# A change to a kernel

A Trainium2 kernel in Tile. Each change is traced through the code before it is run; then its result is given, and at the end why.

## The inputs

From the reference program:

~~~python
kernel_name = 'mk_adaln_d2_jaxref_r8_fb59f9'
~~~

The reference program's inputs, by name, type and shape:

~~~text
L0_attn_x: float32 [32, 256, 128]
L0_attn_w_dk: float32 [128, 128]
L0_attn_b_dk: float32 [128]
L0_attn_w_dv: float32 [128, 128]
L0_attn_b_dv: float32 [128]
L0_attn_w_uk: float32 [128, 128]
L0_attn_b_uk: float32 [128]
L0_attn_w_uv: float32 [128, 128]
L0_attn_b_uv: float32 [128]
L0_attn_w_o: float32 [128, 128]
L0_attn_b_o: float32 [128]
L0_ffn_gate_w: float32 [128, 8]
L0_ffn_w1: float32 [8, 128, 512]
L0_ffn_w2: float32 [8, 512, 128]
L0_ffn_w3: float32 [8, 128, 512]
L0_c: float32 [32, 128]
L0_wmod: float32 [128, 768]
L1_attn_in_proj_w: float32 [512, 128]
L1_attn_out_proj_w: float32 [128, 256]
L1_attn_conv_w_f: float32 [256, 4]
L1_attn_conv_b_f: float32 [256]
L1_attn_x_proj_w_f: float32 [40, 256]
L1_attn_dt_w_f: float32 [256, 8]
L1_attn_dt_b_f: float32 [256]
L1_attn_A_log_f: float32 [256, 16]
L1_attn_D_f: float32 [256]
L1_attn_conv_w_b: float32 [256, 4]
L1_attn_conv_b_b: float32 [256]
L1_attn_x_proj_w_b: float32 [40, 256]
L1_attn_dt_w_b: float32 [256, 8]
L1_attn_dt_b_b: float32 [256]
L1_attn_A_log_b: float32 [256, 16]
L1_attn_D_b: float32 [256]
L1_attn_ln1_g: float32 [128]
L1_attn_ln1_b: float32 [128]
L1_attn_ln_g: float32 [128]
L1_attn_ln_b: float32 [128]
L1_attn_kan_coef: float32 [2, 128, 128, 8]
L1_ffn_gate_w: float32 [128, 8]
L1_ffn_gate_b: float32 [8]
L1_ffn_w1: float32 [8, 128, 512]
L1_ffn_b1: float32 [8, 512]
L1_ffn_w2: float32 [8, 512, 128]
L1_ffn_b2: float32 [8, 128]
L1_c: float32 [32, 128]
L1_wmod: float32 [128, 768]
~~~

## The kernel

This version passes the check below. Parts that the changes do not touch are left out, as marked.

~~~python
# ... lines 1 to 3 stand in the diff
import concourse.bacc as bacc
import concourse.bass as bass
import concourse.tile as tile
from concourse import mybir
from concourse.bass_utils import run_bass_kernel_spmd
from concourse.masks import make_identity, make_upper_triangular
F32 = mybir.dt.float32
U32 = mybir.dt.uint32
AF = mybir.ActivationFunctionType
ALU = mybir.AluOpType
AX = mybir.AxisListType
PSUM = bass.MemoryType.PSUM
DRAM = bass.MemoryType.DRAM
P = 128
D = 128
T = 256
H = 16
DH = 8
HP = 32
E = 8
FF = 512
# ... lines 25 to 32 stand in the diff
DS = 16
DTR = 8
DC = 4
CG = P // DS
RG = 32
NQ = RG // CG
GRID = 8
MOD = 6 * D
SA, CA, GA, SB, CB, GB = range(6)
ROUND = 12582912.0
BIG = 1.0e30
MANUAL = {mybir.EngineType.PE, mybir.EngineType.Activation, mybir.EngineType.DVE, mybir.EngineType.Pool}
TURN = 6.283185
COLS = {}
for _name, _n in (
    ("b_dk", 1), ("b_dv", 1),
    ("conv_b", 2 * NB), ("D", 2 * NB), ("A_log", 2 * NB * DS),
    ("ln1_g", 1), ("ln1_b", 1), ("ln_g", 1), ("ln_b", 1), ("b1", E * NF),
):
    _at = sum(n for _, n in COLS.values())
    COLS[_name] = (_at, _n)
NCOLS = sum(n for _, n in COLS.values())
def body(ctx: ExitStack, tc: tile.TileContext, a: dict, out: bass.AP):
    nc = tc.nc
    n_b = a["x"].shape[0]
    n_t = n_b * T // P
    n_p = n_b // 2
    def pool(stack, name, bufs=1, space=None):
        return stack.enter_context(tc.tile_pool(name=name, bufs=bufs, **({"space": space} if space else {})))
    const = pool(ctx, "const")
    res = pool(ctx, "res")
    scratch = pool(ctx, "scratch", space=DRAM)
    ident = const.tile([P, P], F32, tag="ident", name="ident")
# ... lines 66 to 72 left out
    def col(name, i=0, n=1):
        at = COLS[name][0] + i
        return cols[:, at : at + n]
    iota_e = const.tile([P, E], F32, tag="iota_e", name="iota_e")
    nc.gpsimd.iota(iota_e[:], pattern=[[1, E]], base=0, channel_multiplier=0, allow_small_or_imprecise_dtypes=True)
    xs = []
# ... lines 79 to 83 left out
    mods = []
    with ExitStack() as st:
        mp = pool(st, "modp", 2)
        mps = pool(st, "modps", 2, PSUM)
        for layer in range(2):
# ... lines 89 to 94 left out
            mod = mp.tile([n_b, MOD], F32, tag="mod", name="mod")
            for half in range(2):
                ps = mps.tile([n_b, MOD // 2], F32, tag="ps", name="ps")
                cut = slice(half * MOD // 2, (half + 1) * MOD // 2)
                nc.tensor.matmul(ps[:], sc[:], wmod[:, cut], start=True, stop=True)
                nc.vector.tensor_copy(mod[:, cut], ps[:])
            for which in (CA, CB):
                cut = mod[:, which * D : (which + 1) * D]
                nc.vector.tensor_scalar(cut, cut, 1.0, None, ALU.add)
            for which in (GA, GB):
                cut = mod[:, which * D : (which + 1) * D]
# ... lines 106 to 109 left out
                nc.scalar.activation(size[:], cut, AF.Abs)
                nc.vector.tensor_scalar(size[:], size[:], 0.25, None, ALU.max)
                nc.vector.tensor_tensor(cut, sign[:], size[:], ALU.mult)
            mod_d = scratch.tile([n_b, MOD], F32, tag=f"mod{layer}", name=f"mod{layer}")
            nc.sync.dma_start(mod_d[:], mod[:])
            mods.append(mod_d)
    def norm(sp, to, src, eps, n=4):
        st6 = sp.tile([P, n, 6], F32, tag="st6", name="st6")
        mv = sp.tile([P, n, 2], F32, tag="mv", name="mv")
        for t in range(n):
            nc.vector.bn_stats(st6[:, t, :], src[:, t, :])
            nc.vector.bn_aggr(mv[:, t, :], st6[:, t, :])
        rstd = sp.tile([P, n], F32, tag="rstd", name="rstd")
        nc.vector.tensor_scalar(rstd[:], mv[:, :, 1], eps, None, ALU.add)
        nc.gpsimd.tensor_tensor(rstd[:], rstd[:], mhalf[:, :n], ALU.pow)
        for t in range(n):
            nc.vector.tensor_scalar(
                to[:, t, :], src[:, t, :], mv[:, t, 0:1], rstd[:, t : t + 1], ALU.subtract, ALU.mult
            )
    def per_row(mod, which, n):
        v = mod[:, :, which * D : (which + 1) * D]
        return v.unsqueeze(2).to_broadcast([P, n, 2, D])
    def tiles(t, n):
        return t.rearrange("p (b t) d -> p b t d", b=n)
# ... lines 134 to 139 stand in the diff
        sp = pool(st, "a_sp", 2)
        ap1 = pool(st, "a_1", 1)
        pp = pool(st, "a_p", 3)
        ps_s = pool(st, "a_pss", 3, PSUM)
        ps_m = pool(st, "a_psm", 2, PSUM)
        wdk, wdv, wuk, wuv, wo = (wa.tile([P, D], F32, tag=n, name=n) for n in ("wdk", "wdv", "wuk", "wuv", "wo"))
        for t, n in ((wdk, "w_dk"), (wdv, "w_dv"), (wuk, "w_uk"), (wuv, "w_uv"), (wo, "w_o")):
            nc.sync.dma_start(t[:], a[n])
        rows = wa.tile([P, 3, D], F32, tag="rows", name="rows")
        nc.sync.dma_start(rows[:].rearrange("p a d -> p (a d)"), a["rows"].partition_broadcast(P))
# ... lines 150 to 154 left out
        for i in range(2):
# ... lines 156 to 160 left out
            padded.append(three)
        cosB = cosT[:].unsqueeze(2).to_broadcast([P, 4, H, DH])
        half = DH // 2
# ... lines 164 to 174 left out
        def heads_transposed(to, pad, bb):
            ps = ps_s.tile([P, 2, 2 * T], F32, tag="s", name="s")
            for g in range(4):
                for t in range(2):
                    src = pad[:, 2 * bb + t, 4 * g : 4 * g + 4, :]
                    at = (g % 2) * T + t * P
                    nc.tensor.transpose(ps[:, g // 2, at : at + P], src.rearrange("p h d -> p (h d)"), ident[:])
            nc.scalar.copy(to[:].rearrange("p g t -> p (g t)"), ps[:].rearrange("p i t -> p (i t)"))
        def prepared(p):
            q_pad, k_pad, v_pad = padded[p % 2]
            mod = sp.tile([P, 2, 3 * D], F32, tag="mod", name="mod")
# ... lines 186 to 194 left out
            hT = sp.tile([P, 512], F32, tag="hT", name="hT")
# ... lines 196 to 199 left out
            for wd, wu, bias, row, which in ((wdk, wuk, "b_dk", 0, "k"), (wdv, wuv, "b_dv", 1, "v")):
# ... lines 201 to 212 left out
                if which == "k":
                    kk = ap1.tile([P, 4, D], F32, tag="kk", name="kk")
# ... lines 215 to 234 left out
        def maxima(b):
# ... lines 236 to 242 left out
            for g in range(4):
                for jp in range(2):
                    sc = unit(jp, g, qT, kT)
                    at = 4 * g + 2 * jp
# ... lines 247 to 258 left out
        def attended(b):
# ... lines 260 to 264 left out
            for g in range(4):
                exs = []
                for jp in range(2):
                    sc = unit(jp, g, kT, qmT)
                    ex = pp.tile([P, 2, 2, T], F32, tag="ex", name="ex")
# ... lines 270 to 284 left out
            for t in range(2):
# ... lines 286 to 291 left out
                nc.vector.tensor_tensor(
                    ao[:, t, :].rearrange("p (h d) -> p h d", d=DH),
                    by_head[:, :, 0:DH],
                    inv[:].unsqueeze(2).to_broadcast([P, H, DH]),
                    ALU.mult,
                )
            yield
            ps = ps_m.tile([P, 512], F32, tag="m", name="m")
            transposed(ps, ao, 2)
            aoT = sp.tile([P, T], F32, tag="aoT", name="aoT")
            nc.scalar.copy(aoT[:], ps[:, :T])
            ps = ps_m.tile([P, 512], F32, tag="m", name="m")
# ... lines 304 to 308 left out
            nc.vector.tensor_tensor(
                y[:],
                ps[:, : 2 * D].rearrange("p (t d) -> p t d", t=2),
                rows[:, 2, :].unsqueeze(1).to_broadcast([P, 2, D]),
                ALU.add,
            )
            ga = ready[b][:, bb, GA * D : (GA + 1) * D].unsqueeze(1).to_broadcast([P, 2, D])
# ... lines 316 to 583 stand in the diff
    with ExitStack() as st:
        wc = pool(st, "wc")
        sp = pool(st, "c_sp", 2)
        one = pool(st, "c_one", 1)
        big = pool(st, "c_big", 6)
        ps_a = pool(st, "c_psa", 1, PSUM)
        ps_u = pool(st, "c_psu", 2, PSUM)
        ps_y = pool(st, "c_psy", 1, PSUM)
        ps_m = pool(st, "c_psm", 1, PSUM)
        y_bank = ps_y.tile([P, 2, T], F32, tag="y", name="y")
        m_bank = ps_m.tile([P, 2, T], F32, tag="m", name="m")
        turns = iter(range(10**6))
# ... lines 596 to 600 left out
        nc.sync.dma_start(taps[:].rearrange("p d n c k -> p (d n c k)"), a["conv_rows"].partition_broadcast(P))
        for d in range(2):
            for n in range(NB):
                nc.gpsimd.tensor_tensor(
                    taps[:, d, n],
                    taps[:, d, n],
                    in_w[:, n * P : (n + 1) * P].unsqueeze(1).to_broadcast([P, DC, P]),
# ... lines 608 to 640 left out
            nc.vector.tensor_scalar(skip[:, i, :], ident[:], col("D", i), None, ALU.mult)
        das = []
        for d in range(2):
            das.append([wc.tile([P, 2, 2, T], F32, tag=f"da{d}{i}", name=f"da{d}{i}") for i in range(3)])
# ... lines 645 to 658 left out
        def vector_of(mod, i):
            return mod[:, i * D : (i + 1) * D].unsqueeze(1).to_broadcast([P, 2, D])
        def row_of(b):
            return xs[b // 2][:, 2 * (b % 2) : 2 * (b % 2) + 2, :]
        def normed(to, src, eps):
            st6 = sp.tile([P, 2, 6], F32, tag="st6", name="st6", bufs=3)
            mv = sp.tile([P, 2, 2], F32, tag="mv", name="mv", bufs=4)
# ... lines 666 to 669 left out
            yield
            rstd = sp.tile([P, 2], F32, tag="rstd", name="rstd", bufs=4)
            off = sp.tile([P, 2], F32, tag="off", name="off", bufs=4)
# ... lines 673 to 675 left out
            nc.gpsimd.tensor_scalar(off[:], off[:], -1.0, None, ALU.mult)
            yield
            for t in range(2):
                nc.scalar.activation(
                    to[:, t, :], src[:, t, :], AF.Identity, scale=rstd[:, t : t + 1], bias=off[:, t : t + 1]
                )
            yield
# ... lines 683 to 690 stand in the diff
            nc.gpsimd.tensor_tensor(h[:], h[:], vector_of(mod, CA), ALU.mult)
            nc.gpsimd.tensor_tensor(h[:], h[:], vector_of(mod, SA), ALU.add)
            yield
            o = one.tile([P, 2, D], F32, tag="o", name="o")
            yield from normed(o, h, 1e-12)
            ps = half_bank()
            transposed(ps, o, 2)
            oT = one.tile([P, T], F32, tag="oT", name="oT")
            nc.scalar.activation(oT[:], ps[:], AF.Identity, scale=col("ln1_g"), bias=col("ln1_b"))
            yield
            sz = sp.tile([P, NB, T], F32, tag="sz", name="sz", bufs=3)
            for n in range(NB):
                ps = half_bank()
                at = DI + n * P
                nc.tensor.matmul(ps[:], in_w[:, at : at + P], oT[:], start=True, stop=True)
                nc.scalar.copy(sz[:, n, :], ps[:])
            yield
            xc = sp.tile([P, 2, NB, T], F32, tag="xc", name="xc")
            for d in range(2):
                for n in range(NB):
                    ps = half_bank()
                    for c in range(DC - 1, -1, -1):
                        s = DC - 1 - c
                        to = ps[:, s:T] if d == 0 else ps[:, 0 : T - s]
                        of = oT[:, 0 : T - s] if d == 0 else oT[:, s:T]
# ... lines 716 to 723 left out
            bc = sp.tile([P, 2, 2, T], F32, tag="bc", name="bc")
            for d in range(2):
                for i in range(2):
                    ps = half_bank()
                    for n in range(NB):
                        nc.tensor.matmul(
# ... lines 730 to 734 left out
                            skip_group_check=True,
# ... lines 736 to 739 left out
            for d in range(2):
                ps = half_bank()
                for n in range(NB):
                    nc.tensor.matmul(
# ... lines 744 to 748 left out
                        skip_group_check=True,
                    )
                nc.scalar.copy(xd[0:DTR, d, :], ps[:DTR, :])
            yield
            dt = sp.tile([P, 2, NB, T], F32, tag="dt", name="dt")
            u = sp.tile([P, 2, NB, T], F32, tag="u", name="u")
            for d in range(2):
                for n in range(NB):
                    ps = half_bank()
                    nc.tensor.matmul(ps[:], dt_w[:, d, n * P : (n + 1) * P], xd[:, d, :], start=True, stop=True)
                    nc.scalar.activation(u[:, d, n, :], ps[:], AF.Abs)
                    nc.scalar.activation(dt[:, d, n, :], ps[:], AF.Relu)
                yield
            nc.scalar.activation(u[:], u[:], AF.Exp, scale=-1.0)
            nc.scalar.activation(u[:], u[:], AF.Ln, bias=1.0)
            yield
            nc.gpsimd.tensor_tensor(dt[:], dt[:], u[:], ALU.add)
# ... lines 766 to 772 stand in the diff
            nc.sync.dma_start(mod[:], mods[1][b, GA * D : (CB + 1) * D].partition_broadcast(P))
            ps = half_bank()
            for t in range(2):
                for i in range(2 * NB):
                    nc.tensor.matmul(
                        ps[:, t * D : (t + 1) * D],
# ... lines 779 to 782 left out
                        skip_group_check=True,
                    )
            om = one.tile([P, 2, D], F32, tag="om", name="om")
            nc.scalar.copy(om[:].rearrange("p t d -> p (t d)"), ps[:])
            yield
            yield from normed(om, om, 1e-12)
# ... lines 789 to 791 left out
            nc.scalar.activation(w[:], ps[:], AF.Identity, scale=turn[:, 0:1], bias=turn[:, 1:2])
            yield
            r = one.tile([P, GRID, T], F32, tag="r", name="r")
            m = one.tile([P, GRID, T], F32, tag="mag", name="mag")
            halves = [slice(i * GRID // 2, (i + 1) * GRID // 2) for i in range(2)]
# ... lines 797 to 811 left out
            for k in range(0, GRID, 2):
                ps = half_bank()
                for t in range(2):
                    for i in (k, k + 1):
                        for j, of in enumerate((m, r)):
                            nc.tensor.matmul(
# ... lines 818 to 822 left out
                                skip_group_check=True,
# ... lines 824 to 890 left out
        def scanned(k):
            e = live[k]
            step = 1 if e.d == 0 else -1
            e.hs = big.tile([P, 4, T], F32, tag="hs", name="hs")
# ... lines 895 to 906 left out
        def gathered(k):
# ... lines 908 to 910 left out
            if k % PER_Y == 0:
                nc.tensor.matmul(
# ... lines 913 to 917 left out
                    skip_group_check=True,
                )
            for i in range(4):
                for of in pair:
                    j, r, p, q = of.groups[i]
                    nc.tensor.matmul(
# ... lines 924 to 928 left out
                        skip_group_check=True,
# ... lines 930 to 932 left out
        def gate_y(i):
            b, at = divmod(i, 2 * NB)
# ... lines 935 to 938 left out
            if at == 2 * NB - 1:
                streams.append(back(b, ready.pop(b)[0], gated.pop(b)))
        with tc.manual_schedule(engines=MANUAL):
            started = 0
            for g in range(-3 - FRONT, n_u + 3 * UNITS):
                while started < n_b and g >= UNITS * started - 3 - FRONT:
                    streams.append(front(started))
# ... lines 946 to 956 left out
                    by_c(g)
                if g % 4 == 2 and 0 <= g - 6 < n_u:
                    gate_y((g - 6) // PER_Y)
                streams[:] = [s for s in streams if next(s, s) is not s]
                if g > n_u + 8 and not streams:
                    break
# ... lines 963 to 968 stand in the diff
        ps_h = pool(st, "d_psh", 2, PSUM)
        w1 = wd.tile([P, E, FF], F32, tag="w1", name="w1")
        nc.sync.dma_start(w1[:], a["w1_1"].rearrange("e d f -> d e f"))
        w2 = wd.tile([P, E, NF, D], F32, tag="w2", name="w2")
        nc.sync.dma_start(w2[:], a["w2_1"].rearrange("e (c f) d -> f e c d", f=P))
        b2 = wd.tile([P, E, D], F32, tag="b2", name="b2")
        nc.sync.dma_start(
            b2[:].rearrange("p e d -> p (e d)"), a["b2"].rearrange("e d -> (e d)").partition_broadcast(P)
        )
        gate_b = wd.tile([P, E], F32, tag="gate_b", name="gate_b")
        nc.sync.dma_start(gate_b[:], a["gate_b1"].partition_broadcast(P))
        iota_s = wd.tile([P, SLOTS], F32, tag="iota_s", name="iota_s")
        nc.gpsimd.iota(
            iota_s[:], pattern=[[1, SLOTS]], base=0, channel_multiplier=0, allow_small_or_imprecise_dtypes=True
        )
        pr = wide(rt)
        nc.vector.tensor_tensor(pr[:], lg[:], gate_b[:].unsqueeze(1).to_broadcast([P, n_t, E]), ALU.add)
        top = thin(rt)
        nc.vector.tensor_reduce(top[:], pr[:], AX.X, ALU.max)
        nc.vector.tensor_tensor(pr[:], pr[:], over_e(top[:], n_t), ALU.subtract)
        nc.scalar.activation(pr[:], pr[:], AF.Exp)
        tot = thin(rt)
        nc.vector.tensor_reduce(tot[:], pr[:], AX.X, ALU.add)
        nc.vector.reciprocal(tot[:], tot[:])
        nc.vector.tensor_tensor(pr[:], pr[:], over_e(tot[:], n_t), ALU.mult)
        gate, hot = first_max(rt, pr)
        run, _, ps = running(rt, ps_m, hot, n_t)
# ... lines 996 to 1053 left out
            ob = sp.tile([CAP, D], F32, tag="ob", name="ob")
# ... lines 1055 to 1059 left out
            gb = sp.tile([P, D], F32, tag="gb", name="gb")
# ... lines 1061 to 1064 left out
                got = sp.tile([P, D], F32, tag="got", name="got")
# ... lines 1066 to 1080 left out
    parts = {
        "b_dk": along(w("L0_attn_b_dk")),
        "b_dv": along(w("L0_attn_b_dv")),
        "ln1_g": along(w("L1_attn_ln1_g")),
        "ln1_b": along(w("L1_attn_ln1_b")),
        "ln_g": along(w("L1_attn_ln_g")),
# ... lines 1087 to 1090 left out
        parts[n] = along(*(w(f"L1_attn_{n}_{d}") for d in both))
# ... lines 1092 to 1165 left out
~~~

## The check

Each version is built for the chip and then run in the instruction-level simulator with its race detector on. The run must end, and the outputs must be finite and agree with the reference within bounds. A version can fail by a data race, a semaphore race, a deadlock, NaN or inf, wrong values, a read of memory that it has not written, or a refusal by the build. The simulator fills memory that was never written with NaN and refuses most reads of bytes that still belong to an earlier tile. Tile gives a tile its slot at its first write; tiles of one tag take their slots in the order in which the code first writes them, while other ready work may be reordered; a deadlock over slots is found when the kernel is built.

## Change 1, to the kernel above

~~~diff
--- before.py
+++ after.py
@@ -1,3 +1,4 @@
+import itertools
 import math
 from contextlib import ExitStack
 import numpy as np
@@ -25,8 +26,10 @@
 NF = FF // P
 CAP = 80
 SLOTS = E * CAP
-CH = 16
-BLOCKS = 2 * CH + E - 1
+CHUNKS = 7 * (4,) + (2, 2)
+BR = 2 * P
+WID = D + 2
+WBUF = 3
 ROW = 2 * FF + NF * D
 DI = 256
 NB = DI // P
@@ -134,6 +137,177 @@
     def transposed(ps, src, n):
         for t in range(n):
             nc.tensor.transpose(ps[:, t * P : (t + 1) * P], src[:, t, :], ident[:])
+    names, named = itertools.count(), ""
+    def over_e(v, n):
+        return v.unsqueeze(2).to_broadcast([P, n, E])
+    def restart(prefix):
+        nonlocal names, named
+        names, named = itertools.count(), prefix
+    def wide(pl, n=n_t):
+        k = f"{named}w{next(names)}"
+        return pl.tile([P, n, E], F32, tag=k, name=k)
+    def thin(pl, n=n_t):
+        k = f"{named}t{next(names)}"
+        return pl.tile([P, n], F32, tag=k, name=k)
+    def first_max(pl, v, n=n_t):
+        m = thin(pl, n)
+        nc.vector.tensor_reduce(m[:], v[:], AX.X, ALU.max)
+        eq = wide(pl, n)
+        nc.vector.tensor_tensor(eq[:], v[:], over_e(m[:], n), ALU.is_equal)
+        at = wide(pl, n)
+        nc.vector.tensor_scalar(at[:], eq[:], -float(E), float(E), ALU.mult, ALU.add)
+        nc.vector.tensor_tensor(at[:], at[:], iota_e[:].unsqueeze(1).to_broadcast([P, n, E]), ALU.add)
+        first = thin(pl, n)
+        nc.vector.tensor_reduce(first[:], at[:], AX.X, ALU.min)
+        nc.vector.tensor_tensor(eq[:], at[:], over_e(first[:], n), ALU.is_equal)
+        return m, eq
+    upper = const.tile([P, P], F32, tag="upper", name="upper")
+    make_upper_triangular(nc, upper[:])
+    ones = const.tile([P, P], F32, tag="ones", name="ones")
+    nc.gpsimd.memset(ones[:], 1.0)
+    def running(pl, ps_m, hot, n):
+        flat_hot = hot[:].rearrange("p t e -> p (t e)")
+        ps = ps_m.tile([P, 512], F32, tag="m", name="m")[:, : n * E]
+        nc.tensor.matmul(ps[:], ones[:], flat_hot, start=True, stop=True)
+        k = f"{named}{next(names)}"
+        tots = pl.tile([P, E, n], F32, tag=f"tots{k}", name=f"tots{k}")
+        nc.vector.tensor_copy(tots[:], ps[:].rearrange("p (t e) -> p e t", e=E))
+        cont = pl.tile([P, E, n], F32, tag=f"cont{k}", name=f"cont{k}")
+        nc.gpsimd.memset(cont[:], 1.0)
+        nc.gpsimd.memset(cont[:, :, 0:1], 0.0)
+        so_far = pl.tile([P, E, n], F32, tag=f"sofar{k}", name=f"sofar{k}")
+        nc.vector.tensor_tensor_scan(
+            so_far[:].rearrange("p e t -> p (e t)"),
+            cont[:].rearrange("p e t -> p (e t)"),
+            tots[:].rearrange("p e t -> p (e t)"),
+            0.0,
+            ALU.mult,
+            ALU.add,
+        )
+        nc.vector.tensor_tensor(tots[:], so_far[:], tots[:], ALU.subtract)
+        ps = ps_m.tile([P, 512], F32, tag="m", name="m")[:, : n * E]
+        nc.tensor.matmul(ps[:], upper[:], flat_hot, start=True, stop=True)
+        return tots, so_far, ps
+    n_tok = n_b * T
+    n_blocks = 2 * n_tok // BR + E - 1
+    layer0 = ctx.enter_context(ExitStack())
+    rc = pool(layer0, "r_const")
+    rh = pool(layer0, "r_h")
+    rt = pool(layer0, "r_t")
+    rs = pool(layer0, "r_s", 2)
+    gate0 = rc.tile([P, E], F32, tag="gate0", name="gate0")
+    nc.sync.dma_start(gate0[:], a["gate_w0"])
+    room = E * n_tok
+    rows_in = scratch.tile([room + BR, WID], F32, tag="rows_in", name="rows_in")
+    rows_out = scratch.tile([2 * n_tok, D], F32, tag="rows_out", name="rows_out")
+    FILL = 16
+    blank = rc.tile([P, FILL, WID], F32, tag="blank", name="blank")
+    nc.gpsimd.memset(blank[:], 0.0)
+    nc.gpsimd.memset(blank[:, :, D : D + 1], float(4 * n_tok))
+    def blanked(part, parts):
+        n = room // P // FILL // parts
+        flat = rows_in[0:room, :].rearrange("(p a k) w -> p a (k w)", p=P, k=FILL)
+        nc.scalar.dma_start(
+            flat[:, part * n : (part + 1) * n, :],
+            blank[:].rearrange("p k w -> p (k w)").unsqueeze(1).to_broadcast([P, n, FILL * WID]),
+        )
+        if part == 0:
+            nc.scalar.dma_start(rows_in[room:, :].rearrange("(p k) w -> p k w", k=2), blank[:, 0:2, :])
+    ids = rc.tile([P, n_t], F32, tag="ids", name="ids")
+    nc.gpsimd.iota(ids[:], pattern=[[P, n_t]], base=0, channel_multiplier=1, allow_small_or_imprecise_dtypes=True)
+    ids2 = rc.tile([P, n_t], F32, tag="ids2", name="ids2")
+    nc.gpsimd.tensor_scalar(ids2[:], ids[:], float(n_tok), None, ALU.add)
+    filled = rc.tile([P, E], F32, tag="filled", name="filled")
+    nc.gpsimd.iota(
+        filled[:], pattern=[[n_tok, E]], base=-1, channel_multiplier=0, allow_small_or_imprecise_dtypes=True
+    )
+    def routed(first, n_rows, ps_m):
+        n = 2 * n_rows
+        k = f"{n}_"
+        hs = [rh.tile([P, n, WID], F32, tag=f"h{i}_{n}", name=f"h{i}_{n}") for i in range(2)]
+        lg = rt.tile([P, n, E], F32, tag=k + "lg", name="lg")
+        for i in range(n // 4):
+            p = first // 2 + i
+            mod = rs.tile([P, 2, 2 * D], F32, tag="mod", name="mod")
+            for j in range(2):
+                nc.sync.dma_start(mod[:, j, :], mods[0][2 * p + j, SB * D : (CB + 1) * D].partition_broadcast(P))
+            h = hs[0][:, 4 * i : 4 * i + 4, 0:D]
+            norm(rs, h, xs[p], 1e-5)
+            yield
+            nc.gpsimd.tensor_tensor(tiles(h, 2), tiles(h, 2), per_row(mod, CB - SB, 2), ALU.mult)
+            nc.gpsimd.tensor_tensor(tiles(h, 2), tiles(h, 2), per_row(mod, 0, 2), ALU.add)
+            yield
+            ps = ps_m.tile([P, 512], F32, tag="m", name="m")
+            transposed(ps, h, 4)
+            hT = rs.tile([P, 512], F32, tag="hT", name="hT")
+            nc.scalar.copy(hT[:], ps[:])
+            nc.scalar.copy(hs[1][:, 4 * i : 4 * i + 4, 0:D], h)
+            yield
+            ps = ps_m.tile([P, 512], F32, tag="m", name="m")
+            for t in range(4):
+                nc.tensor.matmul(
+                    ps[:, t * E : (t + 1) * E], hT[:, t * P : (t + 1) * P], gate0[:], start=True, stop=True
+                )
+            nc.vector.tensor_copy(lg[:, 4 * i : 4 * i + 4, :].rearrange("p t e -> p (t e)"), ps[:, : 4 * E])
+            yield
+        restart(k)
+        mag = wide(rt, n)
+        nc.scalar.activation(mag[:], lg[:], AF.Abs)
+        def multiplier(to, m, base):
+            far = wide(rt, n)
+            nc.vector.tensor_tensor(far[:], mag[:], over_e(m[:], n), ALU.max)
+            diff = wide(rt, n)
+            nc.vector.tensor_tensor(diff[:], lg[:], over_e(m[:], n), ALU.subtract)
+            nc.vector.scalar_tensor_tensor(far[:], far[:], 0.02, diff[:], ALU.mult, ALU.add)
+            nc.vector.tensor_scalar(far[:], far[:], 0.0, None, ALU.is_ge)
+            ex = wide(rt, n)
+            nc.vector.tensor_tensor(ex[:], base[:], over_e(m[:], n), ALU.subtract)
+            nc.scalar.activation(ex[:], ex[:], AF.Exp)
+            nc.vector.tensor_tensor(ex[:], ex[:], far[:], ALU.mult)
+            tot = thin(rt, n)
+            nc.vector.tensor_reduce(tot[:], ex[:], AX.X, ALU.add)
+            nc.vector.reciprocal(to, tot[:])
+        of_t = slice(2 * first, 2 * first + n)
+        for to, of in zip(hs, (ids, ids2)):
+            nc.gpsimd.tensor_copy(to[:, :, D], of[:, of_t])
+        m1, hot1 = first_max(rt, lg, n)
+        yield
+        multiplier(hs[0][:, :, D + 1], m1, lg)
+        yield
+        rest = wide(rt, n)
+        nc.vector.tensor_scalar(rest[:], hot1[:], -BIG, None, ALU.mult)
+        nc.vector.tensor_tensor(rest[:], rest[:], lg[:], ALU.add)
+        m2, hot2 = first_max(rt, rest, n)
+        yield
+        multiplier(hs[1][:, :, D + 1], m2, rest)
+        yield
+        hot = wide(rt, n)
+        nc.vector.tensor_tensor(hot[:], hot1[:], hot2[:], ALU.add)
+        before, so_far, within = running(rt, ps_m, hot, n)
+        nc.vector.tensor_tensor(before[:], before[:], filled[:].unsqueeze(2).to_broadcast([P, E, n]), ALU.add)
+        nc.vector.tensor_tensor(filled[:], filled[:], so_far[:, :, n - 1], ALU.add)
+        at = wide(rt, n)
+        nc.vector.tensor_tensor(
+            at[:], before[:].rearrange("p e t -> p t e"), within.rearrange("p (t e) -> p t e", e=E), ALU.add
+        )
+        rows_at = []
+        for i, hot_i in enumerate((hot1, hot2)):
+            nc.vector.tensor_tensor(hot_i[:], hot_i[:], at[:], ALU.mult)
+            row = thin(rt, n)
+            nc.vector.tensor_reduce(row[:], hot_i[:], AX.X, ALU.add)
+            row_u = rt.tile([P, n], U32, tag=f"{k}row{i}", name=f"{k}row{i}")
+            nc.vector.tensor_copy(row_u[:], row[:])
+            rows_at.append(row_u)
+        yield
+        for t in range(n):
+            for row_u, h in zip(rows_at, hs):
+                nc.gpsimd.indirect_dma_start(
+                    out=rows_in[:],
+                    out_offset=bass.IndirectOffsetOnAxis(ap=row_u[:, t : t + 1], axis=0),
+                    in_=h[:, t, :],
+                    in_offset=None,
+                )
+            yield
     with ExitStack() as st:
         wa = pool(st, "wa")
         pads = pool(st, "pads")
@@ -316,268 +490,143 @@
             nc.gpsimd.tensor_tensor(y[:], y[:], ga, ALU.mult)
             nc.gpsimd.tensor_tensor(x, x, y[:], ALU.add)
         ready, scored = {}, {}
+        behind = []
         def together(*work):
             work = [w for w in work if w is not None]
             while work:
                 work = [w for w in work if next(w, work) is not work]
+                if behind and next(behind[0], behind) is behind:
+                    behind.pop(0)
         together(prepared(0))
         ahead = None
         together(maxima(0))
+        starts = list(itertools.accumulate(CHUNKS, initial=0))
         for b in range(n_b):
+            if b in starts[1:]:
+                behind.append(routed(b - CHUNKS[starts.index(b) - 1], CHUNKS[starts.index(b) - 1], ps_m))
+            if b in range(1, 5):
+                blanked(b - 1, 4)
             p, bb = divmod(b, 2)
             if bb == 0:
                 ahead = prepared(p + 1) if p + 1 < n_p else None
             together(attended(b), maxima(b + 1) if b + 1 < n_b else None, ahead if bb == 0 else None)
-    names = iter(range(1000))
-    def over_e(v, n):
-        return v.unsqueeze(2).to_broadcast([P, n, E])
-    def wide(pl, n=n_t):
-        k = f"w{next(names)}"
-        return pl.tile([P, n, E], F32, tag=k, name=k)
-    def thin(pl, n=n_t):
-        k = f"t{next(names)}"
-        return pl.tile([P, n], F32, tag=k, name=k)
-    def first_max(pl, v, n=n_t):
-        m = thin(pl, n)
-        nc.vector.tensor_reduce(m[:], v[:], AX.X, ALU.max)
-        eq = wide(pl, n)
-        nc.vector.tensor_tensor(eq[:], v[:], over_e(m[:], n), ALU.is_equal)
-        at = wide(pl, n)
-        nc.vector.tensor_scalar(at[:], eq[:], -float(E), float(E), ALU.mult, ALU.add)
-        nc.vector.tensor_tensor(at[:], at[:], iota_e[:].unsqueeze(1).to_broadcast([P, n, E]), ALU.add)
-        first = thin(pl, n)
-        nc.vector.tensor_reduce(first[:], at[:], AX.X, ALU.min)
-        nc.vector.tensor_tensor(eq[:], at[:], over_e(first[:], n), ALU.is_equal)
-        return m, eq
-    upper = const.tile([P, P], F32, tag="upper", name="upper")
-    make_upper_triangular(nc, upper[:])
-    ones = const.tile([P, P], F32, tag="ones", name="ones")
-    nc.gpsimd.memset(ones[:], 1.0)
-    def running(pl, ps_m, hot, n):
-        flat_hot = hot[:].rearrange("p t e -> p (t e)")
-        ps = ps_m.tile([P, 512], F32, tag="m", name="m")[:, : n * E]
-        nc.tensor.matmul(ps[:], ones[:], flat_hot, start=True, stop=True)
-        k = next(names)
-        tots = pl.tile([P, E, n], F32, tag=f"tots{k}", name=f"tots{k}")
-        nc.vector.tensor_copy(tots[:], ps[:].rearrange("p (t e) -> p e t", e=E))
-        cont = pl.tile([P, E, n], F32, tag=f"cont{k}", name=f"cont{k}")
-        nc.gpsimd.memset(cont[:], 1.0)
-        nc.gpsimd.memset(cont[:, :, 0:1], 0.0)
-        so_far = pl.tile([P, E, n], F32, tag=f"sofar{k}", name=f"sofar{k}")
-        nc.vector.tensor_tensor_scan(
-            so_far[:].rearrange("p e t -> p (e t)"),
-            cont[:].rearrange("p e t -> p (e t)"),
-            tots[:].rearrange("p e t -> p (e t)"),
-            0.0,
-            ALU.mult,
-            ALU.add,
-        )
-        nc.vector.tensor_tensor(tots[:], so_far[:], tots[:], ALU.subtract)
-        ps = ps_m.tile([P, 512], F32, tag="m", name="m")[:, : n * E]
-        nc.tensor.matmul(ps[:], upper[:], flat_hot, start=True, stop=True)
-        return tots, so_far, ps
-    n_c = n_t // CH
+        while behind:
+            together(behind.pop(0))
     with ExitStack() as st:
-        wb = pool(st, "wb")
-        sp = pool(st, "b_sp", 2)
-        hp = pool(st, "b_h", 2 * CH // 4)
-        lgp = pool(st, "b_lg", 2)
-        rt = pool(st, "b_rt")
-        actp = pool(st, "b_act", 3)
-        gp = pool(st, "b_got", 4)
+        bc = pool(st, "b_c")
+        bp = pool(st, "b_bp", 3)
+        op = pool(st, "b_op", 4)
         ps_m = pool(st, "b_psm", 2, PSUM)
         ps_h = pool(st, "b_psh", 2, PSUM)
         ps_o = pool(st, "b_pso", 2, PSUM)
-        gate0 = wb.tile([P, E], F32, tag="gate0", name="gate0")
-        nc.sync.dma_start(gate0[:], a["gate_w0"])
-        iota_p = wb.tile([P, 1], F32, tag="iota_p", name="iota_p")
+        iota_p = bc.tile([P, 1], F32, tag="iota_p", name="iota_p")
         nc.gpsimd.iota(iota_p[:], pattern=[[0, 1]], base=0, channel_multiplier=1, allow_small_or_imprecise_dtypes=True)
-        iota_k = wb.tile([P, BLOCKS], F32, tag="iota_k", name="iota_k")
+        iota_k = bc.tile([P, n_blocks], F32, tag="iota_k", name="iota_k")
         nc.gpsimd.iota(
-            iota_k[:], pattern=[[1, BLOCKS]], base=0, channel_multiplier=0, allow_small_or_imprecise_dtypes=True
+            iota_k[:], pattern=[[1, n_blocks]], base=0, channel_multiplier=0, allow_small_or_imprecise_dtypes=True
         )
-        zeros = wb.tile([P, D], F32, tag="zeros", name="zeros")
-        nc.gpsimd.memset(zeros[:], 0.0)
-        rows_in, rows_out = [], []
-        for k in range(n_c):
-            t = scratch.tile([BLOCKS * P, D], F32, tag=f"in{k}", name=f"in{k}")
-            nc.sync.dma_start(
-                t[:].rearrange("(k p) d -> p k d", p=P), zeros[:].unsqueeze(1).to_broadcast([P, BLOCKS, D])
+        empty = bc.tile([P, E], F32, tag="empty", name="empty")
+        nc.gpsimd.iota(
+            empty[:], pattern=[[n_tok, E]], base=-1, channel_multiplier=0, allow_small_or_imprecise_dtypes=True
+        )
+        for _ in routed(starts[-2], CHUNKS[-1], ps_m):
+            pass
+        restart("k")
+        blocks = thin(bc, E)
+        nc.vector.tensor_tensor(blocks[:], filled[:], empty[:], ALU.subtract)
+        nc.vector.tensor_scalar(blocks[:], blocks[:], 1.0 / BR, 0.5 - 0.5 / BR, ALU.mult, ALU.add)
+        nc.vector.tensor_scalar(blocks[:], blocks[:], ROUND, None, ALU.add)
+        nc.vector.tensor_scalar(blocks[:], blocks[:], -ROUND, None, ALU.add)
+        upto = thin(bc, E)
+        nc.vector.tensor_tensor_scan(upto[:], ones[:, :E], blocks[:], 0.0, ALU.mult, ALU.add)
+        past = wide(bc, n_blocks)
+        nc.vector.tensor_tensor(
+            past[:],
+            iota_k[:].unsqueeze(2).to_broadcast([P, n_blocks, E]),
+            upto[:].unsqueeze(1).to_broadcast([P, n_blocks, E]),
+            ALU.is_ge,
+        )
+        of = thin(bc, n_blocks)
+        nc.vector.tensor_reduce(of[:], past[:], AX.X, ALU.add)
+        nc.vector.tensor_tensor(past[:], past[:], blocks[:].unsqueeze(1).to_broadcast([P, n_blocks, E]), ALU.mult)
+        at = thin(bc, n_blocks)
+        nc.vector.tensor_reduce(at[:], past[:], AX.X, ALU.add)
+        nc.vector.tensor_tensor(at[:], iota_k[:], at[:], ALU.subtract)
+        nc.vector.tensor_scalar(at[:], at[:], float(P), None, ALU.mult)
+        nc.vector.scalar_tensor_tensor(at[:], of[:], float(n_tok // 2), at[:], ALU.mult, ALU.add)
+        nc.vector.tensor_scalar(at[:], at[:], float(room // 2), iota_p[:], ALU.min, ALU.add)
+        at_u = bc.tile([P, n_blocks], U32, tag="at_u", name="at_u")
+        nc.vector.tensor_copy(at_u[:], at[:])
+        nc.vector.tensor_scalar(of[:], of[:], float(E - 1), float(P), ALU.min, ALU.mult)
+        w_at = thin(bc, n_blocks)
+        nc.vector.tensor_scalar(w_at[:], of[:], iota_p[:], None, ALU.add)
+        same = thin(bc, n_blocks)
+        nc.vector.tensor_tensor(same[:, WBUF:], of[:, WBUF:], of[:, : n_blocks - WBUF], ALU.is_equal)
+        nc.vector.scalar_tensor_tensor(
+            w_at[:, WBUF:], same[:, WBUF:], float(2 * E * P), w_at[:, WBUF:], ALU.mult, ALU.add
+        )
+        w_u = bc.tile([P, n_blocks], U32, tag="w_u", name="w_u")
+        nc.vector.tensor_copy(w_u[:], w_at[:])
+        ws = [bc.tile([P, ROW], F32, tag=f"w{i}", name=f"w{i}") for i in range(WBUF)]
+        two_rows = rows_in[:].rearrange("(r k) w -> r (k w)", k=2)
+        for j in range(n_blocks):
+            w = ws[j % WBUF]
+            nc.gpsimd.indirect_dma_start(
+                out=w[:],
+                out_offset=None,
+                in_=a["moe0"],
+                in_offset=bass.IndirectOffsetOnAxis(ap=w_u[:, j : j + 1], axis=0),
+                bounds_check=E * P - 1,
+                oob_is_err=False,
             )
-            rows_in.append(t)
-            rows_out.append(scratch.tile([BLOCKS * P, D], F32, tag=f"out{k}", name=f"out{k}"))
-        def routed(k):
-            lg = lgp.tile([P, CH, E], F32, tag="lg", name="lg")
-            hs = []
-            for i in range(CH // 4):
-                p = k * CH // 4 + i
-                mod = sp.tile([P, 2, 2 * D], F32, tag="mod", name="mod")
-                for j in range(2):
-                    nc.sync.dma_start(
-                        mod[:, j, :], mods[0][2 * p + j, SB * D : (CB + 1) * D].partition_broadcast(P)
+            h = bp.tile([P, 2, WID], F32, tag="h", name="h", bufs=5)
+            nc.gpsimd.indirect_dma_start(
+                out=h[:].rearrange("p t w -> p (t w)"),
+                out_offset=None,
+                in_=two_rows,
+                in_offset=bass.IndirectOffsetOnAxis(ap=at_u[:, j : j + 1], axis=0),
+            )
+            to_u = bp.tile([P, 2], U32, tag="to_u", name="to_u", bufs=5)
+            nc.vector.tensor_copy(to_u[:], h[:, :, D])
+            ps = ps_m.tile([P, 512], F32, tag="m", name="m")
+            for t in range(2):
+                nc.tensor.transpose(ps[:, t * P : (t + 1) * P], h[:, t, 0:D], ident[:])
+            hT = bp.tile([P, BR], F32, tag="hT", name="hT")
+            nc.vector.tensor_copy(hT[:], ps[:, :BR])
+            g = bp.tile([P, NF, BR], F32, tag="g", name="g")
+            for half in range(2):
+                cut = slice(half * NF // 2, (half + 1) * NF // 2)
+                pa = ps_h.tile([P, NF // 2, BR], F32, tag="pa", name="pa")
+                pb = ps_h.tile([P, NF // 2, BR], F32, tag="pb", name="pb")
+                for i, to in enumerate((pa, pb)):
+                    for c in range(NF // 2):
+                        f = i * FF + (cut.start + c) * P
+                        nc.tensor.matmul(to[:, c, :], w[:, f : f + P], hT[:], start=True, stop=True)
+                nc.scalar.activation(g[:, cut, :], pa[:], AF.Silu)
+                nc.vector.tensor_tensor(g[:, cut, :], g[:, cut, :], pb[:], ALU.mult)
+            po = ps_o.tile([P, 512], F32, tag="po", name="po")
+            o = op.tile([P, 2, D], F32, tag="o", name="o")
+            for t in range(2):
+                for c in range(NF):
+                    f = 2 * FF + c * D
+                    nc.tensor.matmul(
+                        po[:, t * D : (t + 1) * D],
+                        g[:, c, t * P : (t + 1) * P],
+                        w[:, f : f + D],
+                        start=(c == 0),
+                        stop=(c == NF - 1),
+                        skip_group_check=True,
                     )
-                h = hp.tile([P, 4, D], F32, tag="h", name="h")
-                norm(sp, h, xs[p], 1e-5)
-                nc.gpsimd.tensor_tensor(tiles(h, 2), tiles(h, 2), per_row(mod, CB - SB, 2), ALU.mult)
-                nc.gpsimd.tensor_tensor(tiles(h, 2), tiles(h, 2), per_row(mod, 0, 2), ALU.add)
-                hs.append(h)
-                ps = ps_m.tile([P, 512], F32, tag="m", name="m")
-                transposed(ps, h, 4)
-                hT = sp.tile([P, 512], F32, tag="hT", name="hT")
-                nc.scalar.copy(hT[:], ps[:])
-                ps = ps_m.tile([P, 512], F32, tag="m", name="m")
-                for t in range(4):
-                    nc.tensor.matmul(
-                        ps[:, t * E : (t + 1) * E], hT[:, t * P : (t + 1) * P], gate0[:], start=True, stop=True
-                    )
-                nc.vector.tensor_copy(lg[:, 4 * i : 4 * i + 4, :].rearrange("p t e -> p (t e)"), ps[:, : 4 * E])
-            mag = wide(rt, CH)
-            nc.scalar.activation(mag[:], lg[:], AF.Abs)
-            def multiplier(m, base):
-                far = wide(rt, CH)
-                nc.vector.tensor_tensor(far[:], mag[:], over_e(m[:], CH), ALU.max)
-                diff = wide(rt, CH)
-                nc.vector.tensor_tensor(diff[:], lg[:], over_e(m[:], CH), ALU.subtract)
-                nc.vector.scalar_tensor_tensor(far[:], far[:], 0.02, diff[:], ALU.mult, ALU.add)
-                nc.vector.tensor_scalar(far[:], far[:], 0.0, None, ALU.is_ge)
-                ex = wide(rt, CH)
-                nc.vector.tensor_tensor(ex[:], base[:], over_e(m[:], CH), ALU.subtract)
-                nc.scalar.activation(ex[:], ex[:], AF.Exp)
-                nc.vector.tensor_tensor(ex[:], ex[:], far[:], ALU.mult)
-                tot = thin(rt, CH)
-                nc.vector.tensor_reduce(tot[:], ex[:], AX.X, ALU.add)
-                nc.vector.reciprocal(tot[:], tot[:])
-                return tot
-            m1, hot1 = first_max(rt, lg, CH)
-            mult1 = multiplier(m1, lg)
-            rest = wide(rt, CH)
-            nc.vector.tensor_scalar(rest[:], hot1[:], -BIG, None, ALU.mult)
-            nc.vector.tensor_tensor(rest[:], rest[:], lg[:], ALU.add)
-            m2, hot2 = first_max(rt, rest, CH)
-            mult2 = multiplier(m2, rest)
-            hot = wide(rt, CH)
-            nc.vector.tensor_tensor(hot[:], hot1[:], hot2[:], ALU.add)
-            before, so_far, within = running(rt, ps_m, hot, CH)
-            blocks = thin(rt, E)
-            nc.vector.tensor_scalar(
-                blocks[:], so_far[:, :, CH - 1], 1.0 / P, 0.5 - 0.5 / P, ALU.mult, ALU.add
-            )
-            nc.vector.tensor_scalar(blocks[:], blocks[:], ROUND, None, ALU.add)
-            nc.vector.tensor_scalar(blocks[:], blocks[:], -ROUND, None, ALU.add)
-            upto = thin(rt, E)
-            nc.vector.tensor_tensor_scan(upto[:], ones[:, :E], blocks[:], 0.0, ALU.mult, ALU.add)
-            nc.vector.tensor_tensor(blocks[:], upto[:], blocks[:], ALU.subtract)
-            nc.vector.tensor_scalar(blocks[:], blocks[:], float(P), -1.0, ALU.mult, ALU.add)
-            nc.vector.tensor_tensor(
-                before[:], before[:], blocks[:].unsqueeze(2).to_broadcast([P, E, CH]), ALU.add
-            )
-            at = wide(rt, CH)
-            nc.vector.tensor_tensor(
-                at[:], before[:].rearrange("p e t -> p t e"), within.rearrange("p (t e) -> p t e", e=E), ALU.add
-            )
-            rows_at = []
-            for hot_i in (hot1, hot2):
-                nc.vector.tensor_tensor(hot_i[:], hot_i[:], at[:], ALU.mult)
-                row = thin(rt, CH)
-                nc.vector.tensor_reduce(row[:], hot_i[:], AX.X, ALU.add)
-                kk = f"row{next(names)}"
-                row_u = rt.tile([P, CH], U32, tag=kk, name=kk)
-                nc.vector.tensor_copy(row_u[:], row[:])
-                rows_at.append(row_u)
-            kk = f"past{next(names)}"
-            past = rt.tile([P, BLOCKS, E], F32, tag=kk, name=kk)
-            nc.vector.tensor_tensor(
-                past[:],
-                iota_k[:].unsqueeze(2).to_broadcast([P, BLOCKS, E]),
-                upto[:].unsqueeze(1).to_broadcast([P, BLOCKS, E]),
-                ALU.is_ge,
-            )
-            of = thin(rt, BLOCKS)
-            nc.vector.tensor_reduce(of[:], past[:], AX.X, ALU.add)
-            nc.vector.tensor_scalar(of[:], of[:], float(E - 1), float(P), ALU.min, ALU.mult)
-            nc.vector.tensor_scalar(of[:], of[:], iota_p[:], None, ALU.add)
-            kk = f"of{next(names)}"
-            of_u = rt.tile([P, BLOCKS], U32, tag=kk, name=kk)
-            nc.vector.tensor_copy(of_u[:], of[:])
-            for t in range(CH):
-                for row_u in rows_at:
-                    nc.gpsimd.indirect_dma_start(
-                        out=rows_in[k][:],
-                        out_offset=bass.IndirectOffsetOnAxis(ap=row_u[:, t : t + 1], axis=0),
-                        in_=hs[t // 4][:, t % 4, :],
-                        in_offset=None,
-                    )
-            return rows_at, (mult1, mult2), of_u
-        def experts(k, of_u):
-            for j in range(BLOCKS):
-                w = actp.tile([P, ROW], F32, tag="w", name="w")
+                nc.scalar.activation(o[:, t, :], po[:, t * D : (t + 1) * D], AF.Copy, scale=h[:, t, D + 1 : D + 2])
                 nc.gpsimd.indirect_dma_start(
-                    out=w[:],
-                    out_offset=None,
-                    in_=a["moe0"],
-                    in_offset=bass.IndirectOffsetOnAxis(ap=of_u[:, j : j + 1], axis=0),
-                )
-                h = actp.tile([P, D], F32, tag="hb", name="hb", bufs=4)
-                nc.sync.dma_start(h[:], rows_in[k][j * P : (j + 1) * P, :])
-                ps = ps_m.tile([P, 512], F32, tag="m", name="m")
-                nc.tensor.transpose(ps[:, :P], h[:], ident[:])
-                hT = actp.tile([P, P], F32, tag="hbT", name="hbT")
-                nc.vector.tensor_copy(hT[:], ps[:, :P])
-                pa = ps_h.tile([P, NF, P], F32, tag="pa", name="pa")
-                pb = ps_h.tile([P, NF, P], F32, tag="pb", name="pb")
-                for i, to in enumerate((pa, pb)):
-                    for c in range(NF):
-                        at = i * FF + c * P
-                        nc.tensor.matmul(to[:, c, :], w[:, at : at + P], hT[:], start=True, stop=True)
-                s = actp.tile([P, NF, P], F32, tag="s", name="s")
-                nc.scalar.activation(s[:], pa[:], AF.Silu)
-                g = actp.tile([P, NF, P], F32, tag="g", name="g")
-                nc.vector.tensor_tensor(g[:], s[:], pb[:], ALU.mult)
-                po = ps_o.tile([P, 512], F32, tag="po", name="po")
-                for c in range(NF):
-                    at = 2 * FF + c * D
-                    nc.tensor.matmul(po[:, :D], g[:, c, :], w[:, at : at + D], start=(c == 0), stop=(c == NF - 1))
-                o = actp.tile([P, D], F32, tag="ob", name="ob")
-                nc.scalar.copy(o[:], po[:, :D])
-                nc.sync.dma_start(rows_out[k][j * P : (j + 1) * P, :], o[:])
-        def combined(k, rows_at, mults):
-            for i in range(CH // 4):
-                p = k * CH // 4 + i
-                mod = sp.tile([P, 2, D], F32, tag="gb", name="gb")
-                for j in range(2):
-                    nc.sync.dma_start(
-                        mod[:, j, :], mods[0][2 * p + j, GB * D : (GB + 1) * D].partition_broadcast(P)
-                    )
-                acc = sp.tile([P, 4, D], F32, tag="acc", name="acc")
-                for t in range(4):
-                    at = slice(4 * i + t, 4 * i + t + 1)
-                    for c in range(2):
-                        got = gp.tile([P, D], F32, tag="got", name="got")
-                        nc.gpsimd.indirect_dma_start(
-                            out=got[:],
-                            out_offset=None,
-                            in_=rows_out[k][:],
-                            in_offset=bass.IndirectOffsetOnAxis(ap=rows_at[c][:, at], axis=0),
-                        )
-                        if c == 0:
-                            nc.vector.tensor_scalar(acc[:, t, :], got[:], mults[c][:, at], None, ALU.mult)
-                        else:
-                            nc.vector.scalar_tensor_tensor(
-                                acc[:, t, :], got[:], mults[c][:, at], acc[:, t, :], ALU.mult, ALU.add
-                            )
-                nc.vector.tensor_tensor(tiles(acc, 2), tiles(acc, 2), per_row(mod, 0, 2), ALU.mult)
-                nc.vector.tensor_tensor(xs[p][:], xs[p][:], acc[:], ALU.add)
-        ahead = routed(0)
-        done = None
-        for k in range(n_c):
-            rows_at, mults, of_u = ahead
-            if k + 1 < n_c:
-                ahead = routed(k + 1)
-            experts(k, of_u)
-            if done is not None:
-                combined(*done)
-            done = k, rows_at, mults
-        combined(*done)
+                    out=rows_out[:],
+                    out_offset=bass.IndirectOffsetOnAxis(ap=to_u[:, t : t + 1], axis=0),
+                    in_=o[:, t, :],
+                    in_offset=None,
+                    bounds_check=2 * n_tok - 1,
+                    oob_is_err=False,
+                )
+    layer0.close()
     h2_d = [scratch.tile([P, 2, D], F32, tag=f"h2_{b}", name=f"h2_{b}") for b in range(n_b)]
     route = pool(ctx, "route")
     lg = route.tile([P, n_t, E], F32, tag="lg1", name="lg1")
@@ -683,8 +732,20 @@
         ready = {}
         def front(b):
             x = row_of(b)
+            of_two = sp.tile([P, 2, 2, D], F32, tag="of_two", name="of_two")
+            for i in range(2):
+                nc.sync.dma_start(
+                    of_two[:, i], rows_out[i * n_tok + b * T : i * n_tok + (b + 1) * T, :].rearrange("(t p) d -> p t d", p=P)
+                )
+            gb = sp.tile([P, D], F32, tag="gb0", name="gb0")
+            nc.sync.dma_start(gb[:], mods[0][b, GB * D : (GB + 1) * D].partition_broadcast(P))
             mod = sp.tile([P, 2 * D], F32, tag="mod_a", name="mod_a")
             nc.sync.dma_start(mod[:], mods[1][b, 0 : 2 * D].partition_broadcast(P))
+            yield
+            nc.gpsimd.tensor_tensor(of_two[:, 0], of_two[:, 0], of_two[:, 1], ALU.add)
+            nc.gpsimd.tensor_tensor(of_two[:, 0], of_two[:, 0], vector_of(gb, 0), ALU.mult)
+            yield
+            nc.gpsimd.tensor_tensor(x, x, of_two[:, 0], ALU.add)
             yield
             h = sp.tile([P, 2, D], F32, tag="h", name="h", bufs=4)
             yield from normed(h, x, 1e-5)
@@ -766,7 +827,7 @@
             yield
             nc.gpsimd.tensor_tensor(u[:], dt[:], xc[:], ALU.mult)
             ready[b] = h, sz, xc, dt, u, bc
-        FRONT = 23
+        FRONT = 25
         def back(b, h, ys):
             x = row_of(b)
             mod = sp.tile([P, 3 * D], F32, tag="mod_b", name="mod_b")
@@ -963,6 +1024,7 @@
     with ExitStack() as st:
         wd = pool(st, "wd")
         rt = pool(st, "d_rt")
+        restart("d")
         sp = pool(st, "d_sp", 4)
         ps_m = pool(st, "d_psm", 2, PSUM)
         ps_d = pool(st, "d_psd", 1, PSUM)
~~~

### Trace

1. The diff, hunk by hunk.
- Import of `itertools`; `CH`, `BLOCKS` give way to `CHUNKS` (seven 4s, two 2s, sum 32), `BR = 256`, `WID = 130`, `WBUF = 3`.
- Helpers and `upper`, `ones` move ahead of attention; tag names restart by prefix. New pools `r_const`, `r_h`, `r_t` (one slot per tag) and `r_s` (two); DRAM `rows_in`, `rows_out`; `blank`, `ids`, `ids2`, `filled`; the generator `routed`.
- The attention loop drives `routed` through `behind` on PSUM tag `m` of `a_psm`, and calls `blanked` at b = 1 to 4.
- The expert phase works on 256-row blocks, with three fixed weight tiles `ws`, bounded gathers and a bounded scatter.
- `front` reads `rows_out` and `mods[0]`; `FRONT` becomes 25; `restart("d")` is added.

2. Sizes. The sum of `CHUNKS` implies n_b = 32, so n_tok = 8192, n_t = 64, room = 65536, n_blocks = 64 + 7 = 71. `starts` = 0, 4, ..., 28, 30, 32. Chunks are queued at b = 4, ..., 28 (first = 0, ..., 24, four rows each) and at b = 30 (first = 28, two rows). `routed(starts[-2], CHUNKS[-1], ps_m)` takes rows 30 and 31 afterwards. Each chunk is queued after `attended` of its rows has been traced, so `xs[p]` is final.

3. Does blanking cover `rows_in` before the first scatter? `n = room // P // FILL // parts` = 65536/128/16/4 = 8; `flat` has a = 32, so four parts cover it, and part 0 adds rows 65536 to 65791. At b = 4 the generator is only appended; `blanked(3, 4)` is traced before `together` first advances it. The scatter names `out=rows_in[:]`, the whole tile, so Tile orders it after all blanking writes.

4. Scatter rows. `filled` starts at e·8192 − 1. With a diagonal-inclusive `upper`, the first token of expert e lands at e·8192; the removed code used the same −1 with the same `upper`. `hot1` and `hot2` differ per token, so an expert holds at most 8192 rows, and indices are unique within each DMA. `before` adds `filled` ahead of the line that updates it, which gives the offset of earlier chunks. The strided copy `to[:, :, D]` and the reciprocal into `hs[i][:, :, D + 1]` fill the last two columns ahead of the scatter loop. `hs[1]` columns 0:D come from the ScalarE copy of `h`.

5. Can the shared tags lock? `restart(k)` makes each chunk reuse one-slot tags in `rt`, and the fixed tag `h{i}_{n}` does so in `rh`. Only `behind[0]` advances, so a chunk is traced completely before the next starts, and every reader of a tile precedes the next first write under that tag. Every `wide` and `thin` call in one chunk gets a fresh counter value. On tag `m`, each PSUM tile in `routed` is written and read between two yields, `within` included: the `at` add comes before the next `yield`. At most one extra tile passes through while attention holds one of the two slots. The attention lines that use `m` are partly left out; the printed ones at `ps[:, :T]` show no yield between write and read.

6. Block table. `blocks` = round(c/256 + 255/512): c = 0 gives 0.498, so 0; c = 1 gives 0.502, so 1; c = 256 gives 1; c = 257 gives 2. The sum of ceilings is at most 71. `at` = of·4096 + 128·(block within expert), in pair rows of `two_rows`. For trailing blocks of = 8 and `min(room // 2)` gives 32768 + p, at most 32895, and `two_rows` has 65792/2 = 32896 rows. Those rows are the blanked tail, with target 4·8192 = 32768 above `bounds_check` 16383, so their scatter is dropped. Padding rows inside an expert's region carry the same target.

7. Weight reuse. For j = 0, 1, 2 `w_at` = of + p ≤ 1023, so each `ws[i]` is loaded in full. `same` is written and read on columns 3 onward only. For j ≥ 3 with the expert of j − 3, the index gains 2048, passes `bounds_check=E * P - 1`, and the rows are skipped; `ws[j % 3]` then holds block j − 3's expert, by induction the right one. `ws` tiles are allocated once, so the retained bytes stay under their own name. The Trainium skill does not say what an out-of-bounds gather row does to its destination; the value rests on `oob_is_err=False` leaving it untouched, which the printed lines cannot confirm.

8. Expert PSUM. `m` 2 banks, `pa` and `pb` of [128, 2, 256] fp32 are 2 KiB each, 2 + 2 banks, `po` 2: eight in all. In `po`, group t = 0 finishes its four matmuls before t = 1 starts. The Trainium skill, PSUM — Partial Sum Buffer, states that a first matmul clears bits, not data, so t = 0's columns survive, and the second group overwrites its own columns. The ScalarE read of t = 0 and the TensorE write of t = 1 share a bank within one tile, a pair that Tile serializes. VectorE's multiply has one PSUM input, `pb`.

9. Operands. `activation(..., AF.Copy, scale=h[:, t, D + 1 : D + 2])` uses a per-partition scale; the Trainium skill, ScalarE: Activation LUTs, allows a pointer scale, and notes elsewhere that Copy has its own operand handling without naming a ban. GpSimd operands are all SBUF. `to_u` casts exact integers below 2^24. The blanking source broadcasts a middle dim, 16 × 130 contiguous elements per run, 64 descriptors per engine.

10. Is `rows_out` fully written? Each token scatters row id and id + 8192, each gathered once, so all 16384 rows are written. `ids` = 128t + p matches `"(t p) d -> p t d"` at offset b·256. `front` reads after the phase through the tile dependency, sums both, multiplies by GB and adds to `x`, as `combined` did. Two yields are net added around the adds relative to... the hunk shows two new yields plus the kept one, and `FRONT` rises by 2 to match.

11. SBUF. During attention the new pools add about 8.3 KiB (`blank`), 12.5 KiB (`rh`), 8 KiB (`rs`) and roughly 10 KiB (`rt`); phase C gains 5 KiB (`of_two` 2 × 2 KiB, `gb0` 2 × 0.5 KiB). The tile sizes of both phases are left out, so no total can be formed. `layer0.close()` precedes `route`, keeping stack order.

12. Weighing. No fault follows from the printed lines. The open risks, in order met: a space refusal in attention or phase C, then the handling of skipped gather rows. The riskiest new access is the matmul read of `ws[j % WBUF]` after a skipped gather, closed by `same[:, WBUF:]` leaving the first three loads in bounds. The forecast is a pass.

Verdict before the run: it passes the check (chance of passing: 66 in 100).

### Result

The version passed the check.

## Why change 1 passed

A near version read memory that it had not written, or went out of bounds:

~~~text
RuntimeError: Attempt to read data for sbuf tensor h0_8_1416 (id: 177) accessed memory that's potentially conflicting with
  - mod_120 (line 98, 
~~~

From that version to this one:

~~~diff
--- before.py
+++ after.py
@@ -29,5 +29,5 @@
 CHUNKS = 7 * (4,) + (2, 2)
 BR = 2 * P
-WID = D + 4
+WID = D + 2
 WBUF = 3
 ROW = 2 * FF + NF * D
~~~

The tightest place is the scatter at the end of `routed`: `in_=h[:, t, :]` reads all `WID` columns of each `hs` tile. The code writes exactly D + 2 = 130 of them. Columns `0:D` come from `norm` and the GpSimd multiply and add, or from the ScalarE copy for `hs[1]`. Column D comes from `nc.gpsimd.tensor_copy(to[:, :, D], of[:, of_t])`, and column D + 1 from the reciprocal in `multiplier`. `WID = D + 2` makes the read equal to what was written.

The near version had `WID = D + 4`, so columns 130 and 131 had no writer. The message names `h0_8_1416`, which is `hs[0]` of a four-row chunk (n = 8), and `mod_120`, whose line 98 is that of the `mod` tile of the closed pool `modp` (line 95 of the kernel above, moved down by the three lines the change adds before it). It does not name the reading instruction; the scatter is the only printed read of `hs[0]` beyond `0:D`. The rule comes from the check and the message: most reads of bytes still belonging to an earlier tile are refused, this one among them. `blank` is memset over its whole width, so it was safe at either `WID`.

On a chip the two stale columns would likely be carried along and never used (not run). The skipped gathers into `ws` passed in the simulator only; their behaviour on a chip is not run.

The trace in hindsight. The forecast was right. Step 4 decided it: column D and column D + 1 "fill the last two columns ahead of the scatter loop". Step 12 named the `ws` read as riskiest, while the near run broke at this scatter. Step 11's "roughly 10 KiB (`rt`)" is false: 18 wide and 10 thin tiles per chunk size give 4928 (n = 8) + 2464 (n = 4) = 7392 bytes before padding. The pass settles SBUF space, the `Copy` with pointer scale, and skipped gather rows, for the build and simulator only. Step 5's "Only `behind[0]` advances" is false for the drain: `together(behind.pop(0))` advances the popped chunk and the new `behind[0]` in turn, so two chunks interleave if two are still queued there, which depends on yield counts in left-out lines. Step 4 rested on the unseen `make_upper_triangular`, step 5 on left-out uses of tag `m`, step 2 on an inferred n_b, step 7 on assumed `oob_is_err=False` behaviour.

To carry over. Where a change packs data and side values into one row of width `WID` and a DMA reads the whole row, list the writer of each column and check that they add up to `WID`; padding columns need a write under the tile's own name before that read.
